# A change to a kernel

A Trainium2 kernel in Tile. Each change is traced through the code before it is run; then its result is given, and at the end why.

## The inputs

From the reference program:

~~~python
kernel_name = 'mk_adaln_ffn_d1_seqx_r4_7f282e'
_drawn_inputs = setup_inputs
def setup_inputs(seed: int=0):
    np.random.seed(seed)
    _w = jnp.asarray
    def _rec_inputs():
        import jax
        import jax.numpy as jnp
        _rk = jax.random.key(seed)
        x = -7.109e-05 + 0.9999 * jax.random.normal(jax.random.fold_in(_rk, 1), (32, 64, 1024), jnp.float32)
        _lenS = 64 - jax.random.randint(jax.random.fold_in(_rk, 7), (32,), 0, max(1, 64 // 4) + 1, jnp.int32)
        _lenS2 = 64 - jax.random.randint(jax.random.fold_in(_rk, 8), (32,), 0, max(1, 64 // 4) + 1, jnp.int32)
        itok_B_0_15 = jax.random.randint(jax.random.fold_in(_rk, 11), (32,), 0, 16, jnp.int32)
        return (x, itok_B_0_15)
    x, itok_B_0_15 = _rec_inputs()
    def _L0_cond_setup():
        import jax, jax.numpy as jnp
        import numpy as np
        B, C, T = (64, 64, 1024)
        S, D = (16, 64)
        key = jax.random.key(seed)
        k1, k2, k3 = jax.random.split(key, 3)
        x = jax.random.normal(k1, (B, C, T), dtype=jnp.float32)
        condition = jax.random.randint(k2, (B,), 0, S, dtype=jnp.int64)
        bound = float(np.sqrt(6.0 / C))
        weights = jax.random.uniform(k3, (S, C, D), dtype=jnp.float32, minval=-bound, maxval=bound)
        return {'x': x, 'condition': condition, 'weights': weights}
    _L0_cond_all = _L0_cond_setup()
    _L0_cond_in = {k: v for k, v in _L0_cond_all.items() if k in ('weights',)}
    del _L0_cond_all
    def _L0_ffn_setup():
        import jax, jax.numpy as jnp
        import numpy as np
        B, S, D, F = (4, 512, 1024, 4096)
        key = jax.random.key(seed)
        k = jax.random.split(key, 5)
        scale_in = 1.0 / np.sqrt(D)
        scale_out = 1.0 / np.sqrt(F)
        return {'input': jax.random.normal(k[0], (B, S, D), dtype=jnp.float32), 'inter_w': jax.random.normal(k[1], (D, F), dtype=jnp.float32) * scale_in, 'inter_b': jax.random.normal(k[2], (F,), dtype=jnp.float32) * 0.02, 'output_w': jax.random.normal(k[3], (F, D), dtype=jnp.float32) * scale_out, 'output_b': jax.random.normal(k[4], (D,), dtype=jnp.float32) * 0.02}
    _L0_ffn_all = _L0_ffn_setup()
    _L0_ffn_in = {k: v for k, v in _L0_ffn_all.items() if k in ('inter_w', 'inter_b', 'output_w', 'output_b')}
    del _L0_ffn_all
    return {'x': x, 'itok_B_0_15': itok_B_0_15, 'L0_cond_weights': _L0_cond_in['weights'], 'L0_ffn_inter_w': _L0_ffn_in['inter_w'], 'L0_ffn_inter_b': _L0_ffn_in['inter_b'], 'L0_ffn_output_w': _L0_ffn_in['output_w'], 'L0_ffn_output_b': _L0_ffn_in['output_b']}
def setup_inputs(seed=0):
    import zlib
    import numpy as np
    out = dict(_drawn_inputs(seed))
    spreads = {}
    factors = {'L0_ffn_inter_b': 5.585, 'L0_ffn_output_b': 3.976}
    for name, (base, spread) in spreads.items():
        noise = np.random.default_rng([zlib.crc32(name.encode()), seed]).standard_normal(out[name].shape)
        drawn = base * np.exp(spread * noise) if base else spread * noise
        out[name] = jnp.asarray(drawn.astype(out[name].dtype))
    for name, factor in factors.items():
        out[name] = (out[name] * factor).astype(out[name].dtype)
    return out
~~~

## The kernel

This version passes the check below.

~~~python
from contextlib import ExitStack
import concourse.bass as bass
import concourse.tile as tile
from concourse import mybir
from concourse.bass import ts
from concourse._compat import with_exitstack
F32 = mybir.dt.float32
I32 = mybir.dt.int32
AF = mybir.ActivationFunctionType
ALU = mybir.AluOpType
PSUM = bass.MemoryType.PSUM
DRAM = bass.MemoryType.DRAM
LEFT = {1: "11", 2: "12", 3: "s4", 4: "22", 5: "s1", 6: "s2", 7: "s3"}
RIGHT = {1: "11", 2: "21", 3: "22", 4: "t4", 5: "t1", 6: "t2", 7: "t3"}
OUTER = (1, 2, 6, 7, 4, 5, 3)
INNER = (
    (0, 1, "A", True, (0, 0)),
    (1, 2, "B", True, (0, 0)),
    (2, 5, "C", True, (1, 1)),
    (3, 6, "A", False, (0, 1)),
    (5, 3, "C", False, (0, 1)),
    (6, 7, "A", False, (1, 1)),
    (11, 4, "A", False, (1, 0)),
)
SUBS = ((0, 0), (0, 1), (1, 0), (1, 1))
STATE = {
    1: ((("X", None),), None),
    2: ((("D", "X"),), ("D", (0, 0))),
    6: ((("X", "X"),), None),
    7: ((("V", "X"),), None),
    4: ((("D", "V"),), ("D", (1, 0))),
    5: ((("V", "V"), ("X", "X")), ("V", (1, 1))),
    3: ((("X", "X"),), ("X", (0, 1))),
}
@with_exitstack
def kernel_body(
    ctx: ExitStack,
    tc: tile.TileContext,
    x: bass.AP,
    cond: bass.AP,
    cond_w: bass.AP,
    inter_w: bass.AP,
    inter_b: bass.AP,
    output_w: bass.AP,
    output_b: bass.AP,
    out: bass.AP,
):
    nc = tc.nc
    P = 128
    B, C, T = x.shape
    S, _, D = cond_w.shape
    F = inter_w.shape[1]
    assert 2 * C == P and 2 * D == P
    NR = B // 2
    NH = 2
    HR = NR // NH
    NK = T // P
    KQ = NK // 2
    W = 256
    NG = F // (8 * P)
    MAXP = 1024
    dram = ctx.enter_context(tc.tile_pool(name="dram", bufs=1, space=DRAM))
    YD = {"11": 0, "21": 1, "12": 2, "22": 3, "t1": 2, "t2": 4, "t3": 5, "t4": 6}
    y1_d = [dram.tile([P, KQ, 2 * W], F32, name=f"y1_d{n}") for n in range(7)]
    y1_t1 = dram.tile([P, KQ, 2 * W], F32, name="y1_t1")
    hs_d = [
        dram.tile([7, 2, 2, P, NG, 2, W], F32, name=f"hs_d{a}") for a in range(NH)
    ]
    w2t_d = dram.tile([4, 2, 2, P, NG, 2, W], F32, name="w2t_d")
    HS = {"11": 0, "12": 1, "22": 2, "s1": 3, "s2": 4, "s3": 5, "s4": 6}
    WT = {"t1": 0, "t2": 1, "t3": 2, "t4": 3}
    x_rows = x.rearrange("(i j) c t -> i (j c) t", j=2)
    out_rows = out.rearrange("(i j) c t -> i (j c) t", j=2)
    w1_v = inter_w.rearrange("(k p) f -> p k f", p=P)
    w2_v = output_w.rearrange("(s A a u p) n -> a A s u p n", A=2, a=2, u=2, p=P)
    table = cond_w.rearrange("s c d -> (s c) d")
    const = ctx.enter_context(tc.tile_pool(name="const", bufs=1))
    cond_sb = const.tile([P, B], I32, name="cond_sb")
    row_c = const.tile([P, NR], I32, name="row_c")
    rows = const.tile([P, NR], I32, name="rows")
    b1 = const.tile([P, F // P], F32, name="b1")
    wpool = ctx.enter_context(tc.tile_pool(name="w", bufs=6))
    cpool = ctx.enter_context(tc.tile_pool(name="c", bufs=14))
    left1 = ctx.enter_context(ExitStack())
    misc = left1.enter_context(tc.tile_pool(name="misc", bufs=2))
    w1i = left1.enter_context(tc.tile_pool(name="w1i", bufs=8))
    yq = ctx.enter_context(tc.tile_pool(name="yq", bufs=7, side="right"))
    right1 = ctx.enter_context(ExitStack())
    yia = right1.enter_context(tc.tile_pool(name="yia", bufs=3, side="right"))
    x0 = right1.enter_context(ExitStack())
    xpool = x0.enter_context(tc.tile_pool(name="x0", bufs=6, side="right"))
    wsel = x0.enter_context(tc.tile_pool(name="wsel", bufs=1, side="right")).tile(
        [P, NR, D], F32, name="wsel"
    )
    pst = ctx.enter_context(tc.tile_pool(name="pst", bufs=2, space=PSUM))
    psx_ctx = ctx.enter_context(ExitStack())
    psx = psx_ctx.enter_context(tc.tile_pool(name="psx", bufs=3, space=PSUM))
    late = {}
    steps = []
    def at(time, fn, *args):
        steps.append((time, len(steps), fn, args))
    def run():
        for _, _, fn, args in sorted(steps, key=lambda e: e[:2]):
            fn(*args)
        steps.clear()
    def add(eng, o, a, b, sub=False):
        eng.tensor_tensor(o, a, b, ALU.subtract if sub else ALU.add)
    def cut(t):
        n = t.shape[1]
        step = min(n, max(1, MAXP // t.shape[2]))
        return [slice(i, i + step) for i in range(0, n, step)]
    def pool_add(o, a, b, sub=False):
        for c in cut(o):
            add(nc.gpsimd, o[:, c, :], a[:, c, :], b[:, c, :], sub)
    uid = [0]
    def to_psum(src):
        uid[0] += 1
        t = pst.tile([P, 2, W], F32, tag="t", name=f"t{uid[0]}")
        t = t.rearrange("p k n -> p (k n)") if len(src.shape) == 2 else t
        nc.scalar.copy(t, src)
        return t
    def right_sums(time, get, gap=0.5):
        e = {}
        v = nc.vector
        def one():
            e.update(get())
            e["p"] = to_psum(e["12"])
        def two():
            add(v, e["t3"], e["22"], e["p"], sub=True)
        def three():
            add(v, e["t1"], e["p"], e["11"], sub=True)
            e["p"] = to_psum(e["11"])
        def four():
            add(v, e["t2"], e["p"], e["t3"])
            e["p"] = to_psum(e["21"])
        def five():
            add(v, e["t4"], e["p"], e["t2"], sub=True)
        for j, f in enumerate((one, two, three, four, five)):
            at(time + j * gap, f)
    def blk(q, a, b):
        return q[:, 2 * a : 2 * a + 2, ts(b, W)]
    def lblk(q, a, b):
        return blk(q, b, a)
    def start_rows():
        nc.sync.dma_start(cond_sb, cond[None, :].to_broadcast([P, B]))
        cond_v = cond_sb.rearrange("p (i j) -> p j i", j=2)
        for j in range(2):
            half = slice(j * C, (j + 1) * C)
            nc.gpsimd.iota(row_c[half, :], [[0, NR]], channel_multiplier=1)
        for j in range(2):
            half = slice(j * C, (j + 1) * C)
            nc.vector.scalar_tensor_tensor(
                rows[half, :], cond_v[half, j, :], float(C), row_c[half, :],
                op0=ALU.mult, op1=ALU.add,
            )
    def gather(i):
        nc.gpsimd.indirect_dma_start(
            out=wsel[:, i, :],
            out_offset=None,
            in_=table,
            in_offset=bass.IndirectOffsetOnAxis(ap=rows[:, i : i + 1], axis=0),
        )
    XT = {}
    def load_x(i):
        XT[i] = xpool.tile([P, T], F32, tag="x0", name=f"x0_{i}")
        nc.sync.dma_start(XT[i], x_rows[i])
    Y = {}
    Y_ORDER = ("11", "21", "t2", "t3", "t4", "12", "22")
    def new_y(a, n):
        Y[a, n] = yq.tile([P, KQ, 2 * W], F32, tag="yq", name=f"y{n}_{a}")
        if n == "12":
            Y[a, "t1"] = Y[a, n]
    YS = {}
    PY = {}
    def mix(i):
        py = psx.tile([P, 2, NK, D], F32, tag="py", name=f"py{i}")
        for k in range(NK):
            for j in range(2):
                half = slice(j * C, (j + 1) * C)
                nc.tensor.matmul(
                    py[:, j, k, :],
                    XT[i][half, ts(k, P)],
                    wsel[half, i, :],
                    start=True,
                    stop=True,
                )
        PY[i] = py
    def mixed(i):
        a, r = divmod(i, HR)
        Bo, c = divmod(r, HR // 2)
        if a == 0:
            dests = [Y[0, f"{ko + 1}{Bo + 1}"][:, :, ts(c, P)] for ko in range(2)]
        else:
            if c % 2 == 0:
                YS[i // 2] = misc.tile([P, NK, 2 * P], F32, tag="m8", name=f"ys{i}")
            dests = [YS[i // 2][:, ts(ko, KQ), ts(c % 2, P)] for ko in range(2)]
        for ko in range(2):
            o = dests[ko].rearrange("p k (j d) -> p k j d", j=2)
            v = PY[i][:, :, ts(ko, KQ), :].rearrange("p j k d -> p k j d")
            if ko == 0:
                nc.scalar.copy(o, v)
            else:
                nc.vector.tensor_copy(o, v)
    def store_y1(i):
        r = i - HR
        Bo, c = divmod(r, HR // 2)
        for ko in range(2):
            nc.sync.dma_start(
                y1_d[YD[f"{ko + 1}{Bo + 1}"]][:, :, ts(c // 2, 2 * P)],
                YS[i // 2][:, ts(ko, KQ), :],
            )
    def end_mix():
        x0.close()
        psx_ctx.close()
        late["yib"] = right1.enter_context(
            tc.tile_pool(name="yib", bufs=3, side="right", reuse_waits="tile")
        )
        late["acc"] = ctx.enter_context(
            tc.tile_pool(name="psacc", bufs=2, space=PSUM, reuse_waits="tile")
        )
    def outer_y0(k):
        return lambda: {n: Y[0, n][:, k, :] for n in ("11", "12", "21", "22", "t1", "t2", "t3", "t4")}
    def load_piece(k, e):
        raw = misc.tile([P, 4, 2 * W], F32, tag="m8", name=f"yr{k}")
        for j, n in enumerate(("11", "12", "21", "22")):
            nc.sync.dma_start(raw[:, j, :], y1_d[YD[n]][:, k, :])
            e[n] = raw[:, j, :]
    def piece_targets(k, e):
        t = misc.tile([P, 4, 2 * W], F32, tag="m8", name=f"yt{k}")
        e["t1"] = e["12"]
        for j, n in enumerate(("t2", "t3", "t4")):
            e[n] = t[:, j, :]
        return e
    def store_piece(k, e):
        for n in ("t1", "t2", "t3", "t4"):
            d = y1_t1 if n == "t1" else y1_d[YD[n]]
            nc.sync.dma_start(d[:, k, :], e[n])
    def load_y1(n):
        new_y(1, n)
        d = y1_t1 if n == "12" else y1_d[YD[n]]
        nc.sync.dma_start(Y[1, n], d)
    YI = {}
    def inner_y(a, p):
        q = Y[a, RIGHT[p]]
        pool = yia if p in (1, 2) else late["yib"]
        t = lambda n: pool.tile([P, 2, W], F32, tag=f"yi{p}", name=f"y{n}_{a}_{p}")
        YI[a, p] = {
            "11": blk(q, 0, 0),
            "21": blk(q, 1, 0),
            "22": blk(q, 1, 1),
            "12": blk(q, 0, 1),
            "t1": blk(q, 0, 1),
            "t2": t("i2"),
            "t3": t("i3"),
            "t4": t("i4"),
        }
        return YI[a, p]
    W1 = {}
    def load_w1(it, n):
        s = it % NG
        a, b = int(n[0]) - 1, int(n[1]) - 1
        t = wpool.tile([P, KQ, 4 * P], F32, tag="w", name=f"w{n}_{it}")
        nc.sync.dma_start(t, w1_v[:, ts(b, KQ), ts(2 * s + a, 4 * P)])
        W1[it, n] = t
    def outer_w1(it, n):
        l11, l12, l21, l22 = (W1[it, m] for m in ("11", "12", "21", "22"))
        if n in ("s3", "s2"):
            W1[it, n] = wpool.tile([P, KQ, 4 * P], F32, tag="w", name=f"w{n}_{it}")
        if n == "s3":
            pool_add(W1[it, n], l11, l21, sub=True)
        elif n == "s1":
            pool_add(l21, l21, l22)
            W1[it, n] = l21
        elif n == "s2":
            pool_add(W1[it, n], l21, l11, sub=True)
        else:
            pool_add(l12, l12, W1[it, "s2"], sub=True)
            W1[it, n] = l12
    WI = {}
    def inner_w1(it, p):
        q = W1[it, LEFT[p]]
        t = lambda n: w1i.tile([P, 2, W], F32, tag="w1i", name=f"w{n}_{it}_{p}")
        s1 = t("i1") if p in (1, 2, 6) else lblk(q, 1, 0)
        s3, s2, s4 = t("i3"), t("i2"), t("i4")
        if p in (1, 2, 6):
            pool_add(s1, lblk(q, 1, 0), lblk(q, 1, 1))
            pool_add(s2, s1, lblk(q, 0, 0), sub=True)
            pool_add(s4, lblk(q, 0, 1), s2, sub=True)
            pool_add(s3, lblk(q, 0, 0), lblk(q, 1, 0), sub=True)
        else:
            pool_add(s3, lblk(q, 0, 0), lblk(q, 1, 0), sub=True)
            pool_add(s1, lblk(q, 1, 0), lblk(q, 1, 1))
            pool_add(s2, s1, lblk(q, 0, 0), sub=True)
            pool_add(s4, lblk(q, 0, 1), s2, sub=True)
        WI[it, p] = {
            "11": lblk(q, 0, 0),
            "12": lblk(q, 0, 1),
            "22": lblk(q, 1, 1),
            "s1": s1,
            "s2": s2,
            "s3": s3,
            "s4": s4,
        }
    state = {}
    accs = {}
    touched = set()
    def product(blkno, q, nm, mm, operands):
        _, p, bank, start, _ = q
        if start:
            accs[blkno, bank] = late["acc"].tile(
                [P, 2, W], F32, tag=bank, name=f"{nm}{bank}{blkno}"
            )
        mm(accs[blkno, bank], *operands(LEFT[p], RIGHT[p]), start)
    def read(blkno, key, q, nm):
        _, p, bank, _, sub = q
        acc = accs[blkno, bank]
        for tgt, src in STATE[key[1]][0]:
            first = (blkno, tgt, sub) not in touched
            touched.add((blkno, tgt, sub))
            if first and src != tgt:
                t = cpool.tile([P, 2, W], F32, tag="c", name=f"{nm}{tgt}{blkno}_{sub[0]}{sub[1]}")
                if src is None:
                    nc.scalar.copy(t, acc)
                else:
                    add(nc.vector, t, acc, state[src, sub])
                state[tgt, sub] = t
            else:
                t = state[tgt, sub]
                add(nc.vector, t, acc, t)
    def plan_block(base, unit, blkno, key, nm, mm, operands):
        last = {}
        for q in INNER:
            at(base + q[0] * unit, product, blkno, q, nm, mm, operands)
            at(base + (q[0] + 1) * unit, read, blkno, key, q, nm)
            last[q[4]] = base + (q[0] + 1) * unit
        return last
    def mm1(acc, lt, rt, start):
        for u in range(2):
            for k in range(2):
                nc.tensor.matmul(
                    acc[:, u, :],
                    lt[:, k, ts(u, P)],
                    rt[:, k, :],
                    start=start and u == 0 and k == 0,
                    stop=k == 1,
                    skip_group_check=True,
                )
    def mm2(acc, lt, rt, start):
        n = lt.shape[1]
        for v in range(2):
            for k in range(n):
                nc.tensor.matmul(
                    acc[:, v, :],
                    lt[:, k, ts(v, P)],
                    rt[:, k, :],
                    start=start and v == 0 and k == 0,
                    stop=k == n - 1,
                    skip_group_check=True,
                )
    H = {}
    def gelu(it, fin, sub):
        s = it % NG
        t = state[fin[0], sub]
        H[it, fin, sub] = t
        for u in range(2):
            f = 8 * s + 4 * fin[1][0] + 2 * sub[0] + u
            nc.scalar.activation(
                t[:, u, :], t[:, u, :], AF.Gelu_apprx_tanh, bias=b1[:, f : f + 1]
            )
    def store_h(it, fin, n):
        a, s = divmod(it, NG)
        A, Bo = fin[1]
        nc.sync.dma_start(hs_d[a][HS[n], A, Bo, :, s, :, :], H[it, fin, n])
    def hidden(base, it, fin):
        v = nc.vector
        subs = {"11": (0, 0), "12": (1, 0), "21": (0, 1), "22": (1, 1)}
        e = {}
        def get(n):
            H[it, fin, n] = e[n] = H[it, fin, subs[n]]
        def new(n):
            H[it, fin, n] = e[n] = cpool.tile(
                [P, 2, W], F32, tag="c", name=f"h{n}_{it}_{fin[1][0]}{fin[1][1]}"
            )
        def do_gelu(n):
            gelu(it, fin, subs[n])
            get(n)
        def a1():
            e["p"] = to_psum(e["21"])
        def a2():
            new("s3")
            add(v, e["s3"], e["11"], e["p"], sub=True)
        def a3():
            add(v, e["21"], e["p"], e["22"])
            H[it, fin, "s1"] = e["s1"] = e["21"]
            e["p"] = to_psum(e["11"])
        def a4():
            new("s2")
            add(v, e["s2"], e["s1"], e["p"], sub=True)
        def a5():
            e["p"] = to_psum(e["12"])
            new("s4")
        def a6():
            add(v, e["s4"], e["p"], e["s2"], sub=True)
        for n, t in (("11", 2.9), ("21", 6.9), ("22", 7.9), ("12", 12.9)):
            at(base + t, do_gelu, n)
        at(base + 8.3, a1)
        at(base + 9.3, a2)
        at(base + 9.6, a3)
        at(base + 10.6, a4)
        at(base + 13.4, a5)
        at(base + 14.4, a6)
        for n, t in (
            ("11", 4.2), ("22", 9.2), ("s3", 10.5), ("s1", 11), ("s2", 12), ("12", 14.2), ("s4", 15.6),
        ):
            at(base + t, store_h, it, fin, n)
    def load_w2(piece, e):
        s, A, u = piece
        t = misc.tile([P, 2, 2, 2 * W], F32, tag="m8", name=f"w2p_{s}{A}{u}")
        for a in range(2):
            nc.sync.dma_start(
                t[:, a, :, :], w2_v[a, A, s, u].rearrange("p (b n) -> p b n", b=2)
            )
            for b in range(2):
                e[f"{a + 1}{b + 1}"] = t[:, a, b, :]
        e["t1"], e["t2"], e["t3"], e["t4"] = e["12"], e["11"], e["22"], e["21"]
    def store_w2(piece, e):
        s, A, u = piece
        for n, j in WT.items():
            nc.sync.dma_start(
                w2t_d[j, A, :, :, s, u, :].rearrange("q p n -> p q n"),
                e[n].rearrange("p (q n) -> p q n", q=2),
            )
    at(-60, start_rows)
    for i in range(NR):
        at(-50 + 0.1 * i, gather, i)
    for n in Y_ORDER:
        at(-45, new_y, 0, n)
    MIX = 1.4
    t0 = -NR * MIX - 1
    for i in range(NR):
        at(-40 + 0.1 * i if i < 6 else t0 + (i - 6) * MIX + 1.5, load_x, i)
        at(t0 + i * MIX, mix, i)
        at(t0 + i * MIX + 1.6, mixed, i)
        if i >= HR and i % 2 == 1:
            at(t0 + i * MIX + 3, store_y1, i - 1)
    at(-39, load_w1, 0, "11")
    at(-38, load_w1, 0, "12")
    at(t0 + 7 * MIX, load_w1, 0, "21")
    at(t0 + 8.6 * MIX, load_w1, 0, "22")
    at(-1, lambda: nc.sync.dma_start(b1, inter_b.rearrange("(f p) -> p f", p=P)))
    at(t0 + 15.01 * MIX + 1.6, end_mix)
    ty = t0 + 8 * MIX + 1.8
    for k in range(KQ):
        right_sums(ty + 2.2 * k, outer_y0(k))
    right_sums(ty + 2.2 * KQ, lambda: inner_y(0, 1))
    right_sums(ty + 2.2 * KQ + 2.4, lambda: inner_y(0, 2))
    tz = ty + 2.2 * KQ + 5
    for j, p in enumerate((6, 7, 4, 5, 3)):
        right_sums(max(tz, 1.5) + 7 * j, lambda p=p: inner_y(0, p))
    nit = NH * NG
    W_AT = {
        1: -5, "s3": -1.5, "s1": 1.2, 2: 4, "s2": 7, 6: 10, 7: 13, "s4": 18.2,
        4: 21, 5: 24, 3: 27,
    }
    W_LOAD = {"11": 13, "12": 27, "21": 34, "22": 41}
    w2_pieces = [(s, A, u) for s in range(NG) for A in range(2) for u in range(2)]
    for it in range(nit):
        a, s = divmod(it, NG)
        b0 = 49 * it
        if it > 0:
            for n, t in W_LOAD.items():
                at(b0 - 49 + t, load_w1, it, n)
        for n, t in W_AT.items():
            if it == 0:
                t = {1: -12, 2: -9, "s3": -7, "s1": -5}.get(n, t)
            if isinstance(n, str):
                at(b0 + t, outer_w1, it, n)
            else:
                at(b0 + t, inner_w1, it, n)
        for o, p in enumerate(OUTER):
            b = b0 + 7 * o
            plan_block(
                b, 1, 7 * it + o, (it, p), "f", mm1,
                lambda l, r, it=it, p=p, a=a: (WI[it, p][l], YI[a, p][r]),
            )
            fin = STATE[p][1]
            if fin is not None:
                hidden(b, it, fin)
            if it == NG:
                at(b - 49 + 13, load_y1, Y_ORDER[o])
                right_sums(b - 49 + 20, lambda p=p: inner_y(1, p), gap=0.8)
        pieces = []
        if it == 1:
            for k in range(KQ):
                e = {}
                t = b0 + 4 + 11 * k
                at(t, load_piece, k, e)
                right_sums(t + 5, lambda k=k, e=e: piece_targets(k, e), gap=0.8)
                at(t + 10.5, store_piece, k, e)
        elif it >= 2:
            n = -(-len(w2_pieces) // (nit - 2))
            for j in range(n):
                i = (it - 2) * n + j
                if i < len(w2_pieces):
                    e = {}
                    t = b0 + 8 + 8 * j
                    at(t - 6, load_w2, w2_pieces[i], e)
                    right_sums(t, lambda e=e: e, gap=0.8)
                    at(t + 5, store_w2, w2_pieces[i], e)
    end1 = 49 * nit
    U = 4
    at(end1 + 4.01, left1.close)
    at(end1 + 4.02, right1.close)
    def open2():
        late["ws"] = ctx.enter_context(tc.tile_pool(name="ws", bufs=4, reuse_waits="tile"))
        late["hs"] = ctx.enter_context(
            tc.tile_pool(name="hs", bufs=3, side="right", reuse_waits="tile")
        )
        late["xb"] = ctx.enter_context(
            tc.tile_pool(name="xb", bufs=6, side="right", reuse_waits="tile")
        )
        late["b2"] = ctx.enter_context(
            tc.tile_pool(name="b2", bufs=1, side="right", reuse_waits="tile")
        ).tile([P, T], F32, name="b2")
    at(end1 + 4.03, open2)
    at(end1 + 4.04, lambda: nc.sync.dma_start(late["b2"], output_b[None, :].to_broadcast([P, T])))
    RH = {}
    RW = {}
    def load_h(m, ab):
        a, o = divmod(m, 7)
        r, c = int(ab[0]) - 1, int(ab[1]) - 1
        t = yq.tile([P, NG, 2, W], F32, tag="yq", name=f"h{ab}_{m}")
        nc.sync.dma_start(t, hs_d[a][HS[LEFT[OUTER[o]]], c, r])
        RH[m, ab] = t.rearrange("p s u n -> p (s u) n")
    def load_v(m, ab):
        rn = RIGHT[OUTER[m % 7]]
        r, c = int(ab[0]) - 1, int(ab[1]) - 1
        t = wpool.tile([P, NG, 2, W], F32, tag="w", name=f"v{ab}_{m}")
        if rn in WT:
            nc.sync.dma_start(t, w2t_d[WT[rn], r, c])
        else:
            fo, no = int(rn[0]) - 1, int(rn[1]) - 1
            n0 = no * 2 * W + c * W
            for u in range(2):
                nc.sync.dma_start(
                    t[:, :, u, :],
                    w2_v[fo, r, :, u, :, n0 : n0 + W].rearrange("s p n -> p s n"),
                )
        RW[m, ab] = t.rearrange("p s u n -> p (s u) n")
    def sum_h(m, n):
        h = {ab: RH.get((m, ab)) for ab in ("11", "12", "21", "22")}
        if n == "s3":
            RH[m, n] = h["21"]
        else:
            RH[m, n] = late["hs"].tile([P, 2 * NG, W], F32, tag="hs", name=f"h{n}_{m}")
        o = RH[m, n]
        a, b, sub = {
            "s1": (h["21"], h["22"], False),
            "s2": (RH.get((m, "s1")), h["11"], True),
            "s4": (h["12"], RH.get((m, "s2")), True),
            "s3": (h["11"], h["21"], True),
        }[n]
        if m == 0:
            pool_add(o, a, b, sub)
        else:
            add(nc.vector, o, a, b, sub)
    def sum_v(m, n):
        w = {ab: RW.get((m, ab)) for ab in ("11", "12", "21", "22")}
        if n != "t1":
            RW[m, n] = late["ws"].tile([P, 2 * NG, W], F32, tag="ws", name=f"v{n}_{m}")
        if n == "t3":
            pool_add(RW[m, n], w["22"], w["12"], sub=True)
        elif n == "t1":
            pool_add(w["12"], w["12"], w["11"], sub=True)
            RW[m, n] = w["12"]
        elif n == "t2":
            pool_add(RW[m, n], RW[m, "t3"], w["11"])
        else:
            pool_add(RW[m, n], w["21"], RW[m, "t2"], sub=True)
    XB = {}
    def place(m, fin, sub):
        a = m // 7
        i0 = a * HR + sub[0] * (HR // 2) + fin[1][0] * 2
        n0 = fin[1][1] * 2 * W + sub[1] * W
        return slice(i0, i0 + 2), slice(n0, n0 + W)
    def load_xb(m, fin, sub):
        r, c = place(m, fin, sub)
        t = late["xb"].tile([P, 2, W], F32, tag="xb", name=f"xb{m}_{sub[0]}{sub[1]}")
        nc.sync.dma_start(t, x_rows[r, :, c].rearrange("v p n -> p v n"))
        XB[m, sub] = t
    def add_b2(m, fin, sub):
        _, c = place(m, fin, sub)
        for v in range(2):
            t = XB[m, sub][:, v, :]
            add(nc.gpsimd, t, t, late["b2"][:, c])
    def finish(m, fin, sub):
        t = state[fin[0], sub]
        add(nc.vector, t, t, XB[m, sub])
        H[m, sub] = t
    def store_out(m, fin, sub):
        r, c = place(m, fin, sub)
        nc.sync.dma_start(out_rows[r, :, c].rearrange("v p n -> p v n"), H[m, sub])
    for m in range(7 * NH):
        p = OUTER[m % 7]
        b = end1 + 7 * U * m
        def rel(t, first):
            return end1 + first if m == 0 else b + U * t
        for ab, t, f in (("22", -11, -36), ("12", -10.9, -23), ("11", -5.6, -10), ("21", -4.8, -8)):
            at(rel(t, f), load_v, m, ab)
        for ab, t, f in (("11", -7, -21), ("21", -6.9, -20.9), ("22", -6.8, -16.5), ("12", -5.5, -11)):
            at(rel(t, f), load_h, m, ab)
        for n, t, f in (("t3", -5.85, 4.1), ("t1", -4.4, 4.2), ("t2", -3, 4.3), ("t4", -1.6, 4.4)):
            at(rel(t, f), sum_v, m, n)
        for n, t, f in (("s1", -3.9, 4.05), ("s2", -2.9, 4.06), ("s4", -0.9, 4.35), ("s3", 0.1, 4.07)):
            at(rel(t, f), sum_h, m, n)
        last = plan_block(
            b, U, 7 * nit + m, (m, p), "s", mm2,
            lambda l, r, m=m: (RH[m, l], RW[m, r]),
        )
        fin = STATE[p][1]
        if fin is not None:
            for sub in SUBS:
                t = last[sub]
                late_sub = sub == (1, 0)
                at(b + (4.5 if late_sub else -1.6) * U, load_xb, m, fin, sub)
                at(b + (7 if late_sub else 0.6) * U, add_b2, m, fin, sub)
                at(t + 0.3, finish, m, fin, sub)
                at(t + 1.5, store_out, m, fin, sub)
    with tc.manual_schedule():
        run()
_INS = [
    "x",
    "itok_B_0_15",
    "L0_cond_weights",
    "L0_ffn_inter_w",
    "L0_ffn_inter_b",
    "L0_ffn_output_w",
    "L0_ffn_output_b",
]
_OUTS = [((32, 64, 1024), "float32")]
def kernel(**inputs):
    import numpy as _np
    import concourse.bacc as _bacc
    import concourse.tile as _tile
    from concourse import mybir as _mybir
    from concourse.bass_utils import run_bass_kernel_spmd as _run
    nc = _bacc.Bacc("TRN2", target_bir_lowering=False, num_devices=1)
    arrays, args = {}, []
    for name in _INS:
        a = _np.ascontiguousarray(inputs[name])
        arrays[f"in_{name}_dram"] = a
        args.append(
            nc.dram_tensor(
                f"in_{name}_dram", a.shape, _mybir.dt.from_np(a.dtype), kind="ExternalInput"
            ).ap()
        )
    for i, (shape, dtype) in enumerate(_OUTS):
        dt = _mybir.dt.from_np(_np.dtype(dtype))
        args.append(nc.dram_tensor(f"out_{i}_dram", shape, dt, kind="ExternalOutput").ap())
    with _tile.TileContext(nc) as tc:
        kernel_body(tc, *args)
    r = _run(nc, [arrays], core_ids=[0])
    got = tuple(r.results[0][f"out_{i}_dram"] for i in range(len(_OUTS)))
    return got[0]
~~~

## The check

Each version is built for the chip and then run in the instruction-level simulator with its race detector on. The run must end, and the outputs must be finite and agree with the reference within bounds. A version can fail by a data race, a semaphore race, a deadlock, NaN or inf, wrong values, a read of memory that it has not written, or a refusal by the build. The simulator fills memory that was never written with NaN and refuses most reads of bytes that still belong to an earlier tile. Tile gives a tile its slot at its first write; tiles of one tag take their slots in the order in which the code first writes them, while other ready work may be reordered; a deadlock over slots is found when the kernel is built.

## Change 1, to the kernel above

~~~diff
--- before.py
+++ after.py
@@ -75,10 +75,10 @@
     w2_v = output_w.rearrange("(s A a u p) n -> a A s u p n", A=2, a=2, u=2, p=P)
     table = cond_w.rearrange("s c d -> (s c) d")
     const = ctx.enter_context(tc.tile_pool(name="const", bufs=1))
-    cond_sb = const.tile([P, B], I32, name="cond_sb")
-    row_c = const.tile([P, NR], I32, name="row_c")
+    NL = 6
+    b1 = const.tile([P, F // P], F32, name="b1")
     rows = const.tile([P, NR], I32, name="rows")
-    b1 = const.tile([P, F // P], F32, name="b1")
+    wsel_l = const.tile([P, NL, D], F32, name="wsel_l")
     wpool = ctx.enter_context(tc.tile_pool(name="w", bufs=6))
     cpool = ctx.enter_context(tc.tile_pool(name="c", bufs=14))
     left1 = ctx.enter_context(ExitStack())
@@ -89,9 +89,10 @@
     yia = right1.enter_context(tc.tile_pool(name="yia", bufs=3, side="right"))
     x0 = right1.enter_context(ExitStack())
     xpool = x0.enter_context(tc.tile_pool(name="x0", bufs=6, side="right"))
-    wsel = x0.enter_context(tc.tile_pool(name="wsel", bufs=1, side="right")).tile(
-        [P, NR, D], F32, name="wsel"
-    )
+    early = x0.enter_context(tc.tile_pool(name="early", bufs=1, side="right"))
+    cond_sb = early.tile([P, B], I32, name="cond_sb")
+    row_c = early.tile([P, NR], I32, name="row_c")
+    wsel_e = early.tile([P, NR - NL, D], F32, name="wsel_e")
     pst = ctx.enter_context(tc.tile_pool(name="pst", bufs=2, space=PSUM))
     psx_ctx = ctx.enter_context(ExitStack())
     psx = psx_ctx.enter_context(tc.tile_pool(name="psx", bufs=3, space=PSUM))
@@ -153,17 +154,34 @@
                 rows[half, :], cond_v[half, j, :], float(C), row_c[half, :],
                 op0=ALU.mult, op1=ALU.add,
             )
+    def wsel(i):
+        return wsel_e[:, i, :] if i < NR - NL else wsel_l[:, i - (NR - NL), :]
     def gather(i):
         nc.gpsimd.indirect_dma_start(
-            out=wsel[:, i, :],
+            out=wsel(i),
             out_offset=None,
             in_=table,
             in_offset=bass.IndirectOffsetOnAxis(ap=rows[:, i : i + 1], axis=0),
         )
     XT = {}
+    FIRST = (2, 3, 6, 7, 0, 1, 4, 5)
     def load_x(i):
-        XT[i] = xpool.tile([P, T], F32, tag="x0", name=f"x0_{i}")
+        if i in FIRST[6:]:
+            if "x" not in XT:
+                XT["x"] = misc.tile([P, 2, T], F32, tag="m8", name="x0_m")
+            XT[i] = XT["x"][:, FIRST.index(i) - 6, :]
+        else:
+            XT[i] = xpool.tile([P, T], F32, tag="x0", name=f"x0_{i}")
         nc.sync.dma_start(XT[i], x_rows[i])
+    def warm():
+        z = misc.tile([P, 3 * P], F32, tag="m8", name="zeros")
+        nc.vector.memset(z, 0.0)
+        t = psx.tile([P, 2, NK, D], F32, tag="py", name="warm")
+        t = t.rearrange("p j k d -> p (j k d)")
+        for _ in range(12):
+            nc.tensor.matmul(
+                t[:, :W], z[:, :P], z[:, P:], start=True, stop=True
+            )
     Y = {}
     Y_ORDER = ("11", "21", "t2", "t3", "t4", "12", "22")
     def new_y(a, n):
@@ -172,19 +190,21 @@
             Y[a, "t1"] = Y[a, n]
     YS = {}
     PY = {}
-    def mix(i):
-        py = psx.tile([P, 2, NK, D], F32, tag="py", name=f"py{i}")
+    def mix(i, out=None):
+        if out is None:
+            py = psx.tile([P, 2, NK, D], F32, tag="py", name=f"py{i}")
+            out = [py[:, j] for j in range(2)]
         for k in range(NK):
             for j in range(2):
                 half = slice(j * C, (j + 1) * C)
                 nc.tensor.matmul(
-                    py[:, j, k, :],
+                    out[j][:, k, :],
                     XT[i][half, ts(k, P)],
-                    wsel[half, i, :],
+                    wsel(i)[half, :],
                     start=True,
                     stop=True,
                 )
-        PY[i] = py
+        PY[i] = out
     def mixed(i):
         a, r = divmod(i, HR)
         Bo, c = divmod(r, HR // 2)
@@ -196,11 +216,33 @@
             dests = [YS[i // 2][:, ts(ko, KQ), ts(c % 2, P)] for ko in range(2)]
         for ko in range(2):
             o = dests[ko].rearrange("p k (j d) -> p k j d", j=2)
-            v = PY[i][:, :, ts(ko, KQ), :].rearrange("p j k d -> p k j d")
-            if ko == 0:
-                nc.scalar.copy(o, v)
+            for j in range(2):
+                v = PY[i][j][:, ts(ko, KQ), :]
+                if ko == 0:
+                    nc.scalar.copy(o[:, :, j, :], v)
+                else:
+                    nc.vector.tensor_copy(o[:, :, j, :], v)
+    def load_later(i):
+        t = misc.tile([P, 2, T], F32, tag="m8", name=f"xl{i}")
+        XT[i] = t[:, 0, :]
+        YS[i] = t[:, 1, :].rearrange("p (k n) -> p k n", k=NK)
+        nc.sync.dma_start(XT[i], x_rows[i])
+    def mix_later(i):
+        tiles = [pst.tile([P, 2, W], F32, tag="t", name=f"pl{i}_{j}") for j in range(2)]
+        mix(i, [t.rearrange("p a (k d) -> p (a k) d", d=D) for t in tiles])
+    def mixed_later(i):
+        for j in range(2):
+            o = YS[i][:, :, ts(j, D)]
+            if j == 0:
+                nc.scalar.copy(o, PY[i][j])
             else:
-                nc.vector.tensor_copy(o, v)
+                nc.vector.tensor_copy(o, PY[i][j])
+    def store_later(i):
+        Bo, c = divmod(i - HR, HR // 2)
+        for ko in range(2):
+            nc.sync.dma_start(
+                y1_d[YD[f"{ko + 1}{Bo + 1}"]][:, :, ts(c, P)], YS[i][:, ts(ko, KQ), :]
+            )
     def store_y1(i):
         r = i - HR
         Bo, c = divmod(r, HR // 2)
@@ -218,8 +260,11 @@
         late["acc"] = ctx.enter_context(
             tc.tile_pool(name="psacc", bufs=2, space=PSUM, reuse_waits="tile")
         )
-    def outer_y0(k):
-        return lambda: {n: Y[0, n][:, k, :] for n in ("11", "12", "21", "22", "t1", "t2", "t3", "t4")}
+    def outer_y0(a, b):
+        return lambda: {
+            n: blk(Y[0, n], a, b)
+            for n in ("11", "12", "21", "22", "t1", "t2", "t3", "t4")
+        }
     def load_piece(k, e):
         raw = misc.tile([P, 4, 2 * W], F32, tag="m8", name=f"yr{k}")
         for j, n in enumerate(("11", "12", "21", "22")):
@@ -431,32 +476,44 @@
                 e[n].rearrange("p (q n) -> p q n", q=2),
             )
     at(-60, start_rows)
-    for i in range(NR):
-        at(-50 + 0.1 * i, gather, i)
+    at(-59, warm)
+    order = FIRST + (8, 9)
+    for j, i in enumerate(order[:8]):
+        at(-50 + 0.1 * j, gather, i)
     for n in Y_ORDER:
         at(-45, new_y, 0, n)
-    MIX = 1.4
-    t0 = -NR * MIX - 1
-    for i in range(NR):
-        at(-40 + 0.1 * i if i < 6 else t0 + (i - 6) * MIX + 1.5, load_x, i)
-        at(t0 + i * MIX, mix, i)
-        at(t0 + i * MIX + 1.6, mixed, i)
-        if i >= HR and i % 2 == 1:
-            at(t0 + i * MIX + 3, store_y1, i - 1)
-    at(-39, load_w1, 0, "11")
+    MIX = 1.15
+    t0 = -len(order) * MIX - 0.7
+    for j, i in enumerate(order):
+        t = t0 + j * MIX
+        at(-40 + 0.1 * j if j < 8 else t0 + (j - 6) * MIX + 1.5, load_x, i)
+        at(t, mix, i)
+        at(t + MIX + 0.4, mixed, i)
+    at(t0 + 10 * MIX + 1, store_y1, 8)
+    at(-39.65, load_w1, 0, "11")
     at(-38, load_w1, 0, "12")
-    at(t0 + 7 * MIX, load_w1, 0, "21")
-    at(t0 + 8.6 * MIX, load_w1, 0, "22")
+    at(-37, load_w1, 0, "21")
+    at(-36, load_w1, 0, "22")
     at(-1, lambda: nc.sync.dma_start(b1, inter_b.rearrange("(f p) -> p f", p=P)))
-    at(t0 + 15.01 * MIX + 1.6, end_mix)
-    ty = t0 + 8 * MIX + 1.8
-    for k in range(KQ):
-        right_sums(ty + 2.2 * k, outer_y0(k))
-    right_sums(ty + 2.2 * KQ, lambda: inner_y(0, 1))
-    right_sums(ty + 2.2 * KQ + 2.4, lambda: inner_y(0, 2))
-    tz = ty + 2.2 * KQ + 5
+    at(t0 + 10 * MIX + 0.42, end_mix)
+    ty = t0 + 4 * MIX + 1.5
+    right_sums(ty, outer_y0(0, 1))
+    right_sums(ty + 2.3, lambda: inner_y(0, 1))
+    for j, (n, b) in enumerate(((0, 0), (1, 0), (1, 1))):
+        right_sums(ty + 4.6 + 2.3 * j, outer_y0(n, b))
+    right_sums(ty + 11.5, lambda: inner_y(0, 2))
     for j, p in enumerate((6, 7, 4, 5, 3)):
-        right_sums(max(tz, 1.5) + 7 * j, lambda p=p: inner_y(0, p))
+        right_sums(7 * (j + 2) - 4.5, lambda p=p: inner_y(0, p))
+    at(-9, gather, 8)
+    at(-9, gather, 9)
+    later = (11.6, 13.9, 21.8, 26.2, 33, 40)
+    for j, t in enumerate(later):
+        i = NR - NL + j
+        at(7.5 + 3 * j, gather, i)
+        at(max(t - 6, later[j - 2] + 3.3 if j > 1 else 2), load_later, i)
+        at(t, mix_later, i)
+        at(t + 1.4, mixed_later, i)
+        at(t + 3.2, store_later, i)
     nit = NH * NG
     W_AT = {
         1: -5, "s3": -1.5, "s1": 1.2, 2: 4, "s2": 7, 6: 10, 7: 13, "s4": 18.2,
@@ -472,7 +529,7 @@
                 at(b0 - 49 + t, load_w1, it, n)
         for n, t in W_AT.items():
             if it == 0:
-                t = {1: -12, 2: -9, "s3": -7, "s1": -5}.get(n, t)
+                t = {1: -10, 2: -8, "s3": -7, "s1": -5}.get(n, t)
             if isinstance(n, str):
                 at(b0 + t, outer_w1, it, n)
             else:
@@ -493,7 +550,7 @@
         if it == 1:
             for k in range(KQ):
                 e = {}
-                t = b0 + 4 + 11 * k
+                t = b0 + 6 + 10 * k
                 at(t, load_piece, k, e)
                 right_sums(t + 5, lambda k=k, e=e: piece_targets(k, e), gap=0.8)
                 at(t + 10.5, store_piece, k, e)
@@ -605,7 +662,7 @@
         b = end1 + 7 * U * m
         def rel(t, first):
             return end1 + first if m == 0 else b + U * t
-        for ab, t, f in (("22", -11, -36), ("12", -10.9, -23), ("11", -5.6, -10), ("21", -4.8, -8)):
+        for ab, t, f in (("22", -11, -36), ("12", -10.9, -23), ("11", -5.6, -14), ("21", -4.8, -9)):
             at(rel(t, f), load_v, m, ab)
         for ab, t, f in (("11", -7, -21), ("21", -6.9, -20.9), ("22", -6.8, -16.5), ("12", -5.5, -11)):
             at(rel(t, f), load_h, m, ab)
~~~

### Trace

1. The diff, in order.
- `const`: `cond_sb` and `row_c` leave, `wsel_l` [P,6,64] arrives.
- Pool `early` on the right holds `cond_sb`, `row_c` and `wsel_e` [P,10,64].
- `wsel(i)` selects between the two halves. `load_x` puts x 4 and 5 in one `misc` tile of tag `m8`. `warm` adds an `m8` tile, a `py` tile and 12 matmuls.
- `mix`/`mixed` use one PSUM bank per j. The `*_later` functions use `m8` and tag `t` of `pst`.
- `outer_y0(a, b)` works by block instead of by k.
- The prologue has 10 mixes; rows 10..15 are mixed during it 0.
- `inner_w1` times for p=1 and 2 move. `load_piece` moves from `b0 + 4 + 11 * k` to `b0 + 6 + 10 * k`. `load_v` for m=0 moves earlier.

2. SBUF space, in bytes per partition. Left: const 128+64+1536=1728, w 49152, c 28672, misc 16384, w1i 16384, total 112320. Right in the prologue: yq 57344, yia 12288, x0 24576, early 2752, total 96960. The sum is 209280, exactly the old sum. After `end_mix`, right is 57344+12288+30720=100352, and the sum is 212672. The Trainium skill's SBUF page gives 224 KiB less 16 KiB, 212992, described as about 208 KiB. It fits, with few bytes left. Phase 2: 1728+49152+28672+32768 plus 98304 = 210624, which fits. PSUM: pst 2 + psx 6 = 8 banks, later 2+6.

3. Prologue order. `t0 = -12.2`. `load_x` for j=8 at -8.4 takes the x0 slot of row 2, mixed at -12.2; j=9 at -7.25 follows the mix of row 3 at -11.05. Gathers 8 and 9 at -9 precede `mix(8)` at -3. `mixed(9)` stands at t0+11.9 and `end_mix` at t0+11.92, so the `py` read comes before the close. `store_y1(8)` at 0.3 reads a `misc` tile, which stays open. Row 9 writes the second half of `YS[4]` before it. `rows` stays in `const` for the later gathers.

4. `warm`: `z` is 384 wide and fully memset; the output is 256 fp32 columns, half a bank, SBUF operands into PSUM. Nothing reads it, and its `py` slot frees before the fourth `py` tile. No fault.

5. Does the block order of `outer_y0` clash with the in-place `t1` of `inner_y(0, 1)`, which overwrites block (0,1) of Y "11"? `right_sums(ty, outer_y0(0, 1))` ends at ty+2 and the inner chain starts at ty+2.3, so the block has been consumed. Block (0,1) needs rows 2,3,6,7, the last copied at t0+5.0, while ty=t0+6.1. `inner_y(0,1)` needs rows 0,1, copied by t0+7.3, and starts at t0+8.4. Block (0,0) starts at t0+10.7; rows 4,5 are copied by t0+9.6. All four blocks are covered before `inner_y(0, 2)` at 5.4, and that one begins before its outer block at 7; `t1` is written at 6.4, and its first use is the product at 9. Correct data.

6. Later rows and `wsel_l`. Gathers at 7.5, 10.5, ..., 22.5 precede mixes at 11.6, 13.9, 21.8, 26.2, 33, 40. Shapes: `p a (k d) -> p (a k) d` gives [P,8,64], equal to `YS[i][:, :, ts(j, D)]`. The input half is read and the other half written. Stores use column `ts(c, P)`; row 10 has c=2, and `store_y1(8)` covered c=0,1. The last store is at 43.2, before `load_piece` at 55.

7. `pst` has two slots, and `mix_later` takes both until t+1.4. Right chains run 9.5-11.5, 16.5-18.5, 23.5-25.5, 30.5-32.5, 37.5-39.5. Hidden chains run 15.3-17.6, 20.4-21.4, 36.3-38.6, 41.4-42.4. The windows are 11.6-13, 13.9-15.3, 21.8-23.2, 26.2-27.6, 33-34.4, 40-41.4. Two ends touch: 13.9+1.4 against 7+8.3, and 40+1.4 against 28+13.4. In doubles each pair rounds to the same value, and the sort's second key `len(steps)` puts `mixed_later`, added first, in front. This closes.

8. `m8`, bufs=2, in it 0. Loads are at 5.6, 7.9, 15.8, 20.2, 27, 34; stores at 14.8, 17.1, 25, 29.4, 36.2, 43.2. Each third load follows the store two back: 15.8>14.8, 20.2>17.1, 27>25, 34>29.4. At the start, `zeros` is done and x0_m is last read at -4.15, so `ys8` at -1.45 and xl10 find slots.

9. `m8` in it 1, b0=49. Per k: `load_piece` at t writes `yr{k}`; `piece_targets` is called at t+5 and `yt{k}` is first written at t+5.8; `at(t + 10.5, store_piece, k, e)` reads both, because `e["t1"] = e["12"]` lies in `yr` and t2..t4 lie in `yt`. With k=0, t=55: yr0 from 55, yt0 from 60.8, store at 65.5. With k=1, t=65: yr1 is first written at 65, before the store at 65.5. Are both slots taken then? Yes: yr0 and yt0 are the two slots, and each has a reader still to come. The old step of 11 gave loads at 53, 64, 75 and stores at 63.5, 74.5, so each load followed its store.

10. Can anything break this? `load_piece` and `store_piece` both use `nc.sync.dma_start`. The steps are emitted in sorted order inside `tc.manual_schedule()`. The load of yr1 waits for yr0 or yt0 to be released, and those releases wait for stores queued behind it on the same engine. That is a slot cycle. The same happens for k=2 (75 against 75.5). Only a scheduler that pulled the stores in front of the blocked load could avoid it, and the printed lines do not show that under the manual schedule.

11. Remaining places. `load_v` for m=0 at 356 and 369 needs freed `w` slots of it 7: tile 11 after 354, s2 after 368. Both hold. `inner_w1` at -10 and -8 reads tiles loaded at -39.65 and -38, and uses the eight w1i slots as before.

12. Weighing: the SBUF sum is tight but fits, and the data and `pst` timings close. The one fault is the `m8` cycle between `load_piece(1)` and `store_piece(0)`, which in emitted order has no way out and would be met while the kernel is built. The expected result is a deadlock.

Verdict before the run: it deadlocks (chance of passing: 14 in 100).

### Result

The version deadlocked.

~~~text
DeadlockException: Deadlock detected!
Tile yr1_1341 (needed by I-1342, InstDMACopy from kernel.py::271) is waiting for a slot of tag 'm8' of pool 'misc' (bufs=2); all of that tag's slots are held by yr0_1230, yt0_1285.
Tile wi4_1_5_1430 (needed by I-1434, InstTensorTensor from kernel.py::108) is waiting for a slot of tag 'w1i' of pool 'w1i' (bufs=8); all of that tag's slots are held by wi2_1_4_1390, wi2_1_5_1429, wi2_1_7_1300, wi3_1_4_1389, wi3_1_5_1428, wi3_1_7_1299, wi4_1_4_1391, wi4_1_7_1301.
If the tiles on a line above must be live at the same time, raise bufs= for their tag or give some of them another tag.
  line 717, in kernel: with _tile.TileContext(nc) as tc:
~~~

## Trying a fix

Steps 9 and 10 found it: `yr1_1341` is the `m8` tile of `load_piece` at 65, and the holders `yr0_1230` and `yt0_1285` await `store_piece` at 65.5 on the same queue. The waiting `wi4_1_5_1430` is likely a consequence. Each store must precede the next load.

~~~diff
--- before.py
+++ after.py
@@ -554,5 +554,5 @@
                 at(t, load_piece, k, e)
                 right_sums(t + 5, lambda k=k, e=e: piece_targets(k, e), gap=0.8)
-                at(t + 10.5, store_piece, k, e)
+                at(t + 9.9, store_piece, k, e)
         elif it >= 2:
             n = -(-len(w2_pieces) // (nit - 2))
~~~

Stores now stand at 64.9, 74.9, 84.9 and 94.9. They follow the last sums at 63.2 to 93.2 and precede the loads at 65, 75, 85 and the first `load_w2` at 100. No buffer or byte is added. The `w1i` tag keeps its old times in this iteration, so its wait should resolve once the sync queue moves. The remaining risk is a fault in the larger rewrite that the deadlock hid, such as the in-place blocks or the tight SBUF total. Chance of passing: 86 in 100.

The patched version passed the check.

The run confirms the slot cycle over `m8` and bears out the reading of the `w1i` line as a consequence; it was made in the simulator, not on a chip. The patch cures the fault for the check. It keeps the change's piece loads and their period of 10, and gives up only 0.6 of the store's place in the emitted order. Another place to mend is the period in `t = b0 + 6 + 10 * k`.

## Why change 1 failed

Under `tc.manual_schedule()`, where the first write of a tag's next tile and the last read of the old tile whose slot it needs are issued on one engine, the write must come after the read in the emitted order. This rests on the code and the message. Across engines the passing versions do not keep that order: `inner_w1(it, 5)` at b0 + 24 is emitted before the product at b0 + 21 + 3 that last reads a `w1i` tile whose slot it needs. Before the change, a period of 11 against a store at t + 10.5 protected the pieces.

On a chip. The build stops while the instructions are being ordered, so no program exists and nothing reaches a chip.

The trace in hindsight. Steps 9 and 10 decided it and hold. Step 10 rested on `tc.manual_schedule()` keeping the emitted order, which no printed line defines; the deadlock, and the pass once the store stood before the next load, settle that doubt. The SBUF sums in step 2, the two tied times in step 7 and the `m8` sequence in step 8 all recount as written. The pass of the patched version, with only the store's time changed, shows that the rest of the change builds and runs. The freeing times in step 11 are those of each block's last product, which reads a `w` tile. The step's conclusion stands. The trace did not foresee the message's second line about `w1i`.

To carry over. When a hand-timed schedule changes the period of loads and stores issued on one engine, recompute for each load whether the store that frees its slot is still emitted before it. Where one trip fills every slot of the tag, that is the previous trip's store. Here a period of 10 against a lifetime of 10.5 was enough to deadlock.
